# A change to a kernel

A Trainium2 kernel in raw Bass. Each change is traced through the code before it is run; then its result is given, and at the end why.

## The inputs

From the reference program:

~~~python
kernel_name = 'mk_perceiver_d2_seqx_r8_900b1e'
~~~

The reference program's inputs, by name, type and shape:

~~~text
x: float32 [16, 32, 256]
ctx_2048: float32 [16, 512, 256]
mask_BxS2_ik0: int32 [16, 512]
L0_xattn_wq: float32 [256, 256]
L0_xattn_bq: float32 [256]
L0_xattn_wkv: float32 [512, 256]
L0_xattn_bkv: float32 [512]
L0_xattn_wp: float32 [256, 256]
L0_xattn_bp: float32 [256]
L0_attn_Wq: float32 [256, 2048]
L0_attn_Wk: float32 [256, 2048]
L0_attn_Wv: float32 [256, 2048]
L0_attn_Wo: float32 [2048, 256]
L0_attn_lambda_q1: float32 [64]
L0_attn_lambda_k1: float32 [64]
L0_attn_lambda_q2: float32 [64]
L0_attn_lambda_k2: float32 [64]
L0_attn_gn_weight: float32 [2048]
L0_attn_gn_bias: float32 [2048]
L0_ffn_w_gating: float32 [2, 256, 1024]
L0_ffn_w_linear: float32 [1024, 256]
L1_xattn_Wq: float32 [256, 256]
L1_xattn_bq: float32 [256]
L1_xattn_Wk: float32 [256, 256]
L1_xattn_bk: float32 [256]
L1_xattn_Wv: float32 [256, 256]
L1_xattn_bv: float32 [256]
L1_xattn_Wo: float32 [256, 256]
L1_xattn_bo: float32 [256]
L1_xattn_ln_gamma: float32 [256]
L1_xattn_ln_beta: float32 [256]
L1_xattn_residual_scale: float32 []
L1_attn_wq_down: float32 [256, 192]
L1_attn_q_norm_w: float32 [192]
L1_attn_wq_up: float32 [192, 2048]
L1_attn_wq_rope: float32 [192, 1024]
L1_attn_wkv_down: float32 [256, 64]
L1_attn_kv_norm_w: float32 [64]
L1_attn_wkv_up: float32 [64, 4096]
L1_attn_wk_rope: float32 [256, 64]
L1_attn_wo: float32 [2048, 256]
L1_ffn_w_fc: float32 [1024, 256]
L1_ffn_w_proj: float32 [256, 1024]
~~~

## The kernel

This version passes the check below. Parts that the changes do not touch are left out, as marked.

~~~python
import concourse.bass as bass
from concourse import mybir
from contextlib import ExitStack
F32 = mybir.dt.float32
BF16 = mybir.dt.bfloat16
FP8 = mybir.dt.float8e4
I32 = mybir.dt.int32
U32 = mybir.dt.uint32
U16 = mybir.dt.uint16
ALU = mybir.AluOpType
ACT = mybir.ActivationFunctionType
AX = mybir.AxisListType
P = 128
NB = 16
SQ = 32
D = 256
NC = D // P
ROWS = NB * SQ
# ... lines 19 to 25 left out
G = H // HG
# ... lines 27 to 33 left out
def wait(eng, sem, value):
    if isinstance(value, int) and value <= 0:
        return
    eng.wait_ge(sem, value)
class Chain:
    def __init__(self, eng, sem):
        self.eng, self.sem, self.n = eng, sem, 0
    def link(self, ins):
        self.n += 1
        ins.then_inc(self.sem, 1)
        self.eng.wait_ge(self.sem, self.n)
    def mark(self, ins):
        self.n += 1
        ins.then_inc(self.sem, 1)
    def join(self, but=0):
        self.eng.wait_ge(self.sem, self.n - but)
# ... lines 50 to 90 left out
def norm_stats(nc, v, e, f, k, rows=None):
    ts = f.groups[k]
    n, a = len(ts), f.stats + 2 * ts[0]
    for t in ts:
        nc.vector.bn_stats(e.stats[:, t, :], rows(t) if rows else e.X[:, t, :]).then_inc(e.s_stats, 1)
# ... lines 96 to 99 left out
    cols = slice(ts[0], ts[-1] + 1)
    nc.vector.tensor_scalar(e.ve[:, cols], e.mv[:, cols, 1], EPS, None, ALU.add).then_inc(e.s_var, 1)
def norm_power(nc, g, e, f, k):
    cols = slice(f.groups[k][0], f.groups[k][-1] + 1)
    g.wait_ge(e.s_var, f.at + k + 1)
    nc.gpsimd.tensor_tensor(e.rstd[:, cols], e.ve[:, cols], e.neghalf[:, cols], ALU.pow).then_inc(e.s_rstd, 1)
def norm_rows(nc, v, e, f, k, signal=None, rows=None):
    v.wait_ge(e.s_rstd, f.at + k + 1)
    for t in f.groups[k]:
        nc.vector.tensor_scalar(e.Y[:, t, :], rows(t) if rows else e.X[:, t, :], e.mv[:, t, 0:1], e.rstd[:, t:t + 1],
                                ALU.subtract, ALU.mult).then_inc(e.s_y if signal is None else signal, 1)
def keep_busy(nc, e, bank, n):
    for _ in range(n):
        nc.tensor.matmul(bank[:, 0:P], e.ident, e.ident, start=True, stop=True)
# ... lines 114 to 121 left out
def norm_cols(nc, act, e, f, k, bank, dst, scale=None, saturate=None):
# ... lines 123 to 128 left out
def finish(nc, v, e, residual, f, done):
    for k in range(2):
# ... lines 131 to 133 left out
        if k:
            v.sem_inc(done, 1)
# ... lines 136 to 149 left out
def xattn(nc, e, take, sem, L0, d):
    nm, me = ("x0", X0) if L0 else ("x1", X1)
    f = e.fronts[me]
    after = e.fronts[me + 1] if me + 1 < e.stages else None
# ... lines 154 to 209 left out
    B = e.B
    U, S, O = (B[0], B[1]), (B[2], B[3], B[4], B[5]), (B[6], B[7])
    TOKENS, CHANNELS = B[2], O[0][:, D:2 * D]
    TURNB, OUTB, YB = O[1], O[0], O[1] if L0 else O[0]
# ... lines 214 to 222 left out
    def load_early(sp, n):
        cols = lambda a: a.rearrange("(c p) n -> p c n", p=P)
        sp.dma_start(wkv[:, :, 0:D], cols(d.wkT)).then_inc(s_wk, 16)
        load_ctx(sp, 0)
        sp.dma_start(wkv[:, :, D:2 * D], cols(d.wvT)).then_inc(s_kv_in, 16)
# ... lines 228 to 230 left out
    def load_rest(sp):
        cols = lambda a: a.rearrange("(c p) n -> p c n", p=P)
# ... lines 233 to 251 left out
    def separate(g, b):
        mask = e.headmask[:, HG:HG + 2] if L0 else e.headmask[:, 0:HG]
        wait(g, s_scores, 4 * (b + 1 - QBUFS))
        for h in range(NC):
            cols = qT[:, h, b * SQ:(b + 1) * SQ]
# ... lines 257 to 261 left out
    def pool(g):
# ... lines 263 to 274 left out
        for t in range(NT):
            nc.gpsimd.tensor_tensor(e.X[:, t, :], e.X[:, t, :], bo if L0 else bet, ALU.add).then_inc(s_xb, 1)
# ... lines 277 to 299 left out
    def unit_pe(pe, u):
# ... lines 301 to 304 left out
        wait(pe, s_ev[i % 2], 2 * b + i // 2)
# ... lines 306 to 323 left out
    def scores_rows(pe, b):
# ... lines 325 to 327 left out
        wait(pe, s_pT_act, 2 * b)
        wait(pe, s_pT_dve, 2 * b)
# ... lines 330 to 338 left out
    def scores_cols(pe, b, kp):
# ... lines 340 to 343 left out
        wait(pe, s_mx, 4 * b + 2 * kp - 2)
# ... lines 345 to 358 left out
    def values(pe, b, g):
        if L0:
            pe.wait_ge((s_pT_act, s_pT_dve)[g % 2], 2 * b + g // 2 + 1)
        if g == 0:
# ... lines 363 to 368 left out
            wait(pe, s_o, b - 1)
# ... lines 370 to 384 left out
    def turn_taken(pe, t):
# ... lines 386 to 388 left out
        for g in range(G):
            cols = TURNB[:, g * P:(g + 1) * P]
            if L0:
                cols = TURNB.rearrange("p (h r w) -> p h r w", h=NC, r=G)[:, :, g, :]
            last = nc.tensor.transpose(cols, oc[:, g, :], e.ident)
        last.then_inc(s_turned, 1)
    def turn_out(pe, t):
# ... lines 396 to 402 left out
        for c in range(NC):
            cols = slice(c * P, (c + 1) * P)
# ... lines 405 to 563 left out
    def exp_rows(act, b, g):
        act.wait_ge(s_mx, 4 * b + g + 1)
        wait(act, s_pT, 4 * (b - 1) + g + 1)
        nc.scalar.activation(pr[g], S[g], ACT.Exp, bias=nmx[:, g:g + 1]).then_inc(s_exp, 1)
    def exp_cols(act, b, k):
        act.wait_ge(s_mx, 4 * b + k // 2 * 2 + 2)
        if k == 0:
            wait(act, s_pv, 4 * (b - 1))
        nc.scalar.activation(pTk[b % 2][k], clip[k // 2][:, k % 2, :], ACT.Exp, bias=mb[:, b, k:k + 1],
                             scale=m01[:, b, k:k + 1]).then_inc(s_exp, 1)
    def copy_pT_act(act, b, g):
        act.wait_ge(s_pT, 4 * b + g + 1)
        wait(act, s_pv, 4 * (b - 1) + g + 1)
        nc.scalar.activation(pT[g].rearrange("p k q -> p (k q)"), S[g], ACT.Copy).then_inc(s_pT_act, 1)
    def take_out(act, b):
        act.wait_ge(s_pv, 4 * b + 4)
        u = b % BPT
        if u == 0:
            wait(act, s_turned, b // BPT)
        nc.scalar.activation(oc[:, :, u * SQ:(u + 1) * SQ], O[b % 2][:, 0:G * SQ].rearrange("p (g q) -> p g q", g=G),
                             ACT.Copy).then_inc(s_o, 1)
    def copy_out_cols(act, t):
# ... lines 586 to 588 left out
        wait(act, s_rows, t)
# ... lines 590 to 624 left out
    def act(act):
# ... lines 626 to 640 left out
        else:
            act.wait_ge(s_qT, 1)
            act.wait_ge(s_small, 1)
            nc.scalar.activation(qT[:, 0, :], B[4], ACT.Identity, bias=bs[:, 0:1], scale=DH ** -0.5).then_inc(s_qT_out, 1)
# ... lines 645 to 667 left out
    def maximum(v, b, g):
        v.wait_ge(s_scores, 4 * b + g + 1)
        nc.vector.tensor_reduce(nmx[:, g:g + 1], S[g], AX.X, ALU.max, negate=True).then_inc(s_mx, 1)
    def copy_pT_dve(v, b, g):
        v.wait_ge(s_pT, 4 * b + g + 1)
        wait(v, s_pv, 4 * (b - 1) + g + 1)
        nc.vector.tensor_copy(pT[g].rearrange("p k q -> p (k q)"), S[g]).then_inc(s_pT_dve, 1)
    def clip_cols(v, b, i):
        kp, r = i // 2, i % 2
        v.wait_ge(s_scores, 4 * b + i + 1)
        wait(v, s_exp, 4 * b + 2 * kp - 2)
# ... lines 679 to 681 left out
    def rows_ready(v, t):
# ... lines 683 to 689 left out
        else:
# ... lines 691 to 694 left out
            nc.vector.scalar_tensor_tensor(out=rc[:, 3, :], in0=rc[:, 2, :], scalar=1e-8, in1=o[:, :, DH],
                                           op0=ALU.add, op1=ALU.mult).then_inc(s_rc, 1)
# ... lines 697 to 703 left out
    def rows_whole(v, t):
# ... lines 705 to 707 left out
        if L0:
            e.ch.link(nc.vector.tensor_tensor(orow[:, t, :], orow[:, t, :], bv, ALU.add))
            whole_rows(nc, e.ch, orow[:, t:t + 1, :], 1, qx, whole[:, t:t + 1, :])
            v.sem_inc(s_or, 1)
        else:
            nc.vector.tensor_tensor(orow[:, t, :], orow[:, t, :], bv, ALU.add).then_inc(s_or, 1)
    def residual(v, t):
# ... lines 715 to 717 left out
        if L0:
# ... lines 719 to 721 left out
            nc.vector.tensor_tensor(e.X[:, t, :], orow[:, t, :], e.X[:, t, :], ALU.add).then_inc(s_res, 1)
        else:
            nc.vector.tensor_tensor(delta, OUTB[:, D:2 * D], bo, ALU.add).then_inc(s_res, 1)
    def delta_stats(v, t):
# ... lines 726 to 730 left out
        nc.vector.tensor_scalar(dve_, dmv[:, 1:2], rs2, EPS, ALU.mult, ALU.add).then_inc(s_dvar, 1)
    def delta_add(v, t):
# ... lines 733 to 736 left out
        e.ch.link(nc.vector.tensor_scalar(delta, delta, dmv[:, 0:1], drs, ALU.subtract, ALU.mult))
        e.ch.link(nc.vector.tensor_tensor(delta, delta, gam, ALU.mult))
        v.wait_ge(s_xb, t + 1)
        e.ch.link(nc.vector.tensor_tensor(e.X[:, t, :], e.X[:, t, :], delta, ALU.add))
# ... lines 741 to 784 left out
    def before_dve(v):
        v.wait_ge(s_w, 16 * n_weights)
        if not L0:
            e.ch.mark(nc.vector.tensor_scalar(m01, maski, 0.5, None, ALU.is_gt))
            e.ch.link(nc.vector.tensor_scalar(rs, rs, 0.0, 0.3, ALU.max, ALU.min))
            e.ch.mark(nc.vector.tensor_scalar(mb, m01, 50.0, -50.0, ALU.mult, ALU.add))
            e.ch.mark(nc.vector.tensor_tensor(rs2, rs, rs, ALU.mult))
            e.ch.join()
# ... lines 793 to 796 left out
    def dve(v, done):
        if L0:
# ... lines 799 to 804 left out
            e.ch.mark(nc.vector.tensor_copy(identb, e.ident))
            whole_rows(nc, e.ch, wq, NC, qq, wq8)
            v.sem_inc(s_wq, 1)
            e.ch.mark(nc.vector.tensor_scalar(swq, qq.s[:, 0:NC], DH ** -0.5, None, ALU.mult))
# ... lines 809 to 812 left out
            v.sem_inc(e.s_y, NT)
            v.wait_ge(s_wT, 1)
            nc.vector.tensor_copy(wqT.rearrange("p c n -> p (c n)"), B[2]).then_inc(s_wT_out, 1)
            whole_rows(nc, e.ch, wp, NC, qp, wp8)
            v.sem_inc(s_wq, 1)
            v.wait_ge(s_qT, 1)
            e.ch.link(nc.vector.tensor_copy(pr[0], TOKENS))
            for c in range(NC):
                v.wait_ge(s_qT, c + 1)
                nc.vector.scalar_tensor_tensor(out=qT[:, c, :], in0=B[4 + c], scalar=swq[:, c:c + 1], in1=pr[0],
                                               op0=ALU.mult, op1=ALU.mult).then_inc(s_small, 1)
            v.wait_ge(s_wT, 2)
            nc.vector.tensor_copy(wpT.rearrange("p c n -> p (c n)"), B[3]).then_inc(s_wT_out, 1)
            v.wait_ge(s_wT, 3)
            nc.vector.tensor_copy(swp, CHANNELS).then_inc(s_wT_out, 1)
        else:
            before_dve(v)
            v.wait_ge(s_qT, 2)
            nc.vector.tensor_scalar(qT[:, 1, :], B[5], bq[:, 1:2], DH ** -0.5, ALU.add, ALU.mult).then_inc(s_qT_out, 1)
# ... lines 832 to 836 left out
        last = NT - 1
# ... lines 838 to 850 left out
        v.sem_inc(done, 1)
# ... lines 852 to 861 left out
def attn(nc, e, take, sem, d):
    s_w = sem("a0_weights")
    f, after = e.fronts[A0], e.fronts[F0] if F0 < e.stages else None
# ... lines 865 to 872 left out
    wq, wk = ([take([P, NC, 2 * DV]) for _ in range(2)] for _ in range(2))
    gw, gb = take([P, H]), take([P, H])
    qT, kT = ([take([P, ROWS]) for _ in range(2)] for _ in range(2))
    va = [take([P, NT, 2 * DV]) for _ in range(2)]
    sc, ex = ([take([P, 2, NT, SQ]) for _ in range(2)] for _ in range(2))
    pr, mx, sm = take([P, NT, SQ]), take([P, 2, NT]), take([P, 2, NT])
    pT = [take([P, NT, 2 * SQ]) for _ in range(2)]
    gst, gve, grs = take([P, 2, 6]), take([P, NT]), [take([P, NT]) for _ in range(2)]
    nrm, oT = ([take([P, NT, DV]) for _ in range(2)] for _ in range(2))
    lv, lp, ls, le, nlam = take([P, 4, DA]), take([P, 2, DA]), take([P, 2]), take([P, 2]), take([P, 1])
    wmean = take([P, NC, 2])
    B = e.B
    PROJ, TB, ACC = (B[0], B[1]), B[5], (B[6], B[7])
    SC = e.psum[:, 2:4, 0:NT * SQ].rearrange("p c (t k) -> p c t k", t=NT)
    OB = e.psum[:, 2:4, P:3 * P]
    N_W = 7
    gw_scale = 1.0 - LAMBDA_INIT
    def load_early(sp):
        sp.dma_start(wv, d.L0_attn_Wv.rearrange("(c p) n -> p c n", p=P)).then_inc(s_wv, 16)
        for i, l in enumerate((d.L0_attn_lambda_q1, d.L0_attn_lambda_q2, d.L0_attn_lambda_k1, d.L0_attn_lambda_k2)):
# ... lines 893 to 903 left out
    def centre_dve(v, p):
# ... lines 905 to 907 left out
        nc.vector.tensor_reduce(wmean, w, AX.X, ALU.add).then_inc(s_centre, 1)
# ... lines 909 to 911 left out
        for c in range(NC):
            ins = nc.vector.tensor_tensor(w[:, c], w[:, c], wmean[:, c, :].unsqueeze(2).to_broadcast([P, 2, DV]), ALU.subtract)
            if c == NC - 1:
                ins.then_inc(s_centre, 1)
    def small_dve(v):
        v.wait_ge(s_small_in, 16 * 6)
        e.ch.link(nc.vector.tensor_tensor(lp, lv[:, 0:2, :], lv[:, 2:4, :], ALU.mult))
        nc.vector.tensor_reduce(ls, lp, AX.X, ALU.add).then_inc(s_lam, 1)
        e.ch.mark(nc.vector.tensor_scalar(gw, gw, gw_scale, None, ALU.mult))
        e.ch.link(nc.vector.tensor_scalar(gb, gb, gw_scale, None, ALU.mult))
        v.sem_inc(s_lam, 1)
# ... lines 923 to 937 left out
    def home(g):
        return (B[0], B[1], B[4], B[5])[g] if g < EARLY else PROJ[g % 2]
    def project_part(pe, g, cols):
        w, f = (wq, wk)[g % 2][0], slice(g // 2 * DV, (g // 2 + 1) * DV)
        for c in range(NC):
            last = nc.tensor.matmul(home(g)[:, cols], w[:, c, f], e.yT[:, c, cols], start=(c == 0), stop=(c == NC - 1))
        return last
    def project_early(pe, *numbers):
        pe.wait_ge(s_w_in[0], 32)
        for g in range(*numbers):
            project_part(pe, g, slice(0, HEAD))
    def project(pe, g):
# ... lines 950 to 952 left out
        wait(pe, s_qkv, g - 1 if g >= EARLY + 2 else g - EARLY + 1)
        bank = PROJ[g % 2]
        if j < 4:
            if j == 0:
                pe.wait_ge(s_w_in[p % 2], 32 * (p // 2 + 1))
            w, f = (wq, wk)[j % 2][p % 2], slice(j // 2 * DV, (j // 2 + 1) * DV)
# ... lines 959 to 968 left out
    def scores(pe, h):
        u = h % 2
        pe.wait_ge(s_qkv, 6 * (h // 2) + 2 * u + 2)
        wait(pe, s_sub, h)
        wait(pe, s_var, h - 1)
        for t in range(NT):
            for c in range(2):
                a = slice(DA * c, DA * c + DA)
                for k in range(BPT):
                    r = slice(t * P + k * SQ, t * P + (k + 1) * SQ)
                    last = nc.tensor.matmul(B[2 + c][k * SQ:(k + 1) * SQ, t * SQ:(t + 1) * SQ], qT[u][a, r], kT[u][a, r],
                                            start=True, stop=True)
        last.then_inc(s_scores, 1)
    def values(pe, h):
# ... lines 983 to 985 left out
        wait(pe, s_norm, h)
        pe.wait_ge(s_sub, min(h + 2, H))
        for t in range(NT):
            for r in range(2):
                a, q = slice(64 * r, 64 * r + 64), slice(t % 2 * 64, t % 2 * 64 + 64)
# ... lines 991 to 993 left out
    def turn(pe, h):
        pe.wait_ge(s_norm, h + 1)
        wait(pe, s_oT, h)
# ... lines 997 to 999 left out
    def out_rows(pe, h):
        pe.wait_ge(s_oT, h + 1)
        for t in range(NT):
            ins = nc.tensor.matmul(ACC[t // 2][:, (t % 2) * D:(t % 2 + 1) * D], oT[h % 2][:, t, :], wo[:, h, :],
# ... lines 1004 to 1009 left out
    def pe(pe):
        pe.wait_ge(e.s_yT_out, f.all)
        for g in range(EARLY):
            project_part(pe, g, slice(HEAD, ROWS)).then_inc(s_proj, 1)
# ... lines 1014 to 1040 left out
    def copy_projected(act, g):
# ... lines 1042 to 1045 left out
        if j < 4:
            wait(act, s_scores, 2 * p + j // 2 - 1)
            dst = (qT, kT)[j % 2][j // 2]
        else:
            wait(act, s_pv, 2 * p - 2)
            dst = va[p % 2][:, 2 * j - 8:2 * j - 6, :].rearrange("p t f -> p (t f)")
        nc.scalar.activation(dst, home(g), ACT.Copy).then_inc(s_qkv, 1)
    def copy_oT(act, h):
        act.wait_ge(s_turn, h + 1)
        wait(act, s_rows, 2 * (h - 1))
        nc.scalar.activation(oT[h % 2].rearrange("p t (r x) -> p r t x", r=2),
                             TB.rearrange("p (r t x) -> p r t x", r=2, t=NT), ACT.Identity,
                             bias=gb[:, h:h + 1], scale=gw[:, h:h + 1]).then_inc(s_oT, 1)
    def act(act):
# ... lines 1060 to 1062 left out
        for h in range(H):
            g = 3 * h + 2
            act.wait_ge(s_sub, h + 1)
            nc.scalar.activation(ex[h % 2], sc[h % 2], ACT.Exp, scale=DA ** -0.5).then_inc(s_exp, 1)
# ... lines 1067 to 1080 left out
    def statistics(v, h):
# ... lines 1082 to 1086 left out
        wait(v, s_rstd, h)
        m2 = gst.rearrange("p a (t k) -> p (a t) k", t=2)[:, :, 2]
        nc.vector.tensor_scalar(gve, m2, 1.0 / DV, EPS, ALU.mult, ALU.add).then_inc(s_var, 1)
    def normalise(v, h):
        v.wait_ge(s_rstd, h + 1)
        wait(v, s_turn, h - 1)
# ... lines 1093 to 1096 left out
    def softmax_top(v, h):
        u = h % 2
        v.wait_ge(s_scores, h + 1)
        nc.vector.tensor_reduce(mx, SC, AX.X, ALU.max).then_inc(s_soft, 1)
        v.wait_ge(s_soft, 5 * h + 1)
        nc.vector.tensor_tensor(sc[u], SC, mx.unsqueeze(3).to_broadcast([P, 2, NT, SQ]), ALU.subtract).then_inc(s_sub, 1)
    over_keys = lambda x: x.rearrange("p c t -> p (c t)").unsqueeze(2).to_broadcast([P, 2 * NT, SQ])
    flat = lambda x: x.rearrange("p c t k -> p (c t) k")
    def softmax_rest(v, h):
        u = h % 2
        v.wait_ge(s_exp, h + 1)
        nc.vector.tensor_reduce(sm, ex[u], AX.X, ALU.add).then_inc(s_soft, 1)
# ... lines 1109 to 1115 left out
        nc.vector.tensor_tensor(pr, ex[u][:, 0, :, :], ex[u][:, 1, :, :], ALU.add).then_inc(s_pr, 1)
        v.wait_ge(s_pr, h + 1)
        wait(v, s_pv, h - 1)
# ... lines 1119 to 1121 left out
    def dve(v, done):
        v.wait_ge(s_lamexp, 1)
        e.ch.link(nc.vector.tensor_tensor(nlam, le[:, 1:2], le[:, 0:1], ALU.subtract))
        e.ch.link(nc.vector.tensor_scalar(nlam, nlam, LAMBDA_INIT, None, ALU.subtract))
# ... lines 1126 to 1136 left out
        def residual(t):
            v.wait_ge(s_rows, 2 * (H - 1) + t // 2 + 1)
            return nc.vector.tensor_tensor(e.X[:, t, :], ACC[t // 2][:, (t % 2) * D:(t % 2 + 1) * D], e.X[:, t, :], ALU.add)
# ... lines 1140 to 1142 left out
E4M3_MIN = 2.0 ** -6
E4M3_SHIFT = 1.5 * 2.0 ** 20
def round_e4m3_f32(nc, ch, z, step, out):
    ch.link(nc.vector.tensor_scalar(step.bitcast(U32), z.bitcast(U32), 0x7F800000, None, ALU.bitwise_and))
    ch.link(nc.vector.tensor_scalar(step, step, E4M3_MIN, E4M3_SHIFT, ALU.max, ALU.mult))
    ch.link(nc.vector.tensor_tensor(z, z, step, ALU.add))
    return nc.vector.tensor_tensor(out, z, step, ALU.subtract)
HID = 1024
HT = HID // P
def ffn0(nc, e, take, sem, d):
    f, after = e.fronts[F0], e.fronts[X1] if X1 < e.stages else None
    s_w, s_w8, s_gate, s_up, s_gate_bf, s_gelu, s_up_bf, s_prod, s_act, s_rows = (
        sem(f"f0_{n}") for n in ("weights", "w8", "gate", "up", "gate_bf16", "gelu", "up_bf16", "product", "acts", "out_rows"))
    wg, wl = take([P, 2, NC, HID]), take([P, HT, D])
    wg8, wl8 = take([P, 2, NC, HID], FP8), take([P, HT, D], FP8)
    y8 = take([P, NC, ROWS], FP8)
    gb, gl, ub = ([take([P, ROWS], BF16) for _ in range(2)] for _ in range(3))
    acts = take([P, HT, ROWS], BF16)
# ... lines 1161 to 1164 left out
    B = e.B
    TB, ACC = (B[4], B[5]), (B[6], B[7])
# ... lines 1167 to 1170 left out
    def cast_act(act, k):
        if k == 4:
            act.wait_ge(s_w, 32)
        for n in {4 + i: (i,) for i in range(8)}.get(k, ()):
            part = slice(512 * n, 512 * n + 512)
            nc.scalar.activation(flat(wg8)[:, part], flat(wg)[:, part], ACT.Copy, saturate=False).then_inc(s_w8, 1)
        for n in {11: (0,), 12: (1,), 13: (2,), 14: (3,)}.get(k, ()):
            part = slice(2 * n, 2 * n + 2)
# ... lines 1179 to 1185 left out
    def gate_up(pe, h):
        if h >= HT:
            return
        for j, (signal, used) in enumerate(((s_gate, s_gate_bf), (s_up, s_up_bf))):
            wait(pe, used, h - 1)
            bank = B[2 + 2 * (h % 2) + j]
            for c in range(NC):
                last = nc.tensor.matmul(bank, wg8[:, j, c, h * P:(h + 1) * P], y8[:, c, :],
                                        start=(c == 0), stop=(c == NC - 1))
            last.then_inc(signal, 1)
    def out_rows(pe, h):
        pe.wait_ge(s_act, h + 1)
        for t in range(NT):
            ins = nc.tensor.matmul(ACC[t // 2][:, (t % 2) * D:(t % 2 + 1) * D], acts[:, h, t * P:(t + 1) * P], wl8[:, h, :],
                                   start=(h == 0 and t % 2 == 0), stop=(h == HT - 1 and t % 2 == 1))
# ... lines 1201 to 1204 left out
    def pe(pe):
# ... lines 1206 to 1212 left out
        for h in range(HT):
# ... lines 1214 to 1218 left out
        for h in range(HT - 2, HT):
            for u in units(17 - HT + h):
# ... lines 1221 to 1224 left out
    def act(act):
        for u in units(6):
            e.phases[X1].unit_act(act, u)
        for k in range(2):
            norm_cols(nc, act, e, f, k, TB[k], y8, saturate=False)
        for h in range(HT):
            act.wait_ge(s_gate, h + 1)
            nc.scalar.activation(gb[h % 2], B[2 + 2 * (h % 2)], ACT.Copy).then_inc(s_gate_bf, 1)
            act.wait_ge(s_up, h + 1)
            wait(act, s_prod, h - 1)
            nc.scalar.activation(ub[h % 2], B[3 + 2 * (h % 2)], ACT.Copy).then_inc(s_up_bf, 1)
            act.wait_ge(s_gate_bf, h + 1)
            nc.scalar.activation(gl[h % 2], gb[h % 2], ACT.Gelu_apprx_tanh).then_inc(s_gelu, 1)
            for u in units(7 + h):
                e.phases[X1].unit_act(act, u)
        for u in units(15, 16, 17, 18, 19):
            e.phases[X1].unit_act(act, u)
    def dve(v, done):
        for h in range(HT):
            a, step, shifted = acts[:, h, :], steps[h % 2], shifts[h % 2]
            v.wait_ge(s_up_bf, h + 1)
            v.wait_ge(s_gelu, h + 1)
            nc.vector.tensor_tensor(a, gl[h % 2], ub[h % 2], ALU.mult).then_inc(s_prod, 1)
            v.wait_ge(s_prod, h + 1)
            e.ch.link(nc.vector.tensor_scalar(step.bitcast(U16), a.bitcast(U16), 0x7F80, None, ALU.bitwise_and))
            e.ch.link(nc.vector.tensor_scalar(step, step, E4M3_MIN, E4M3_SHIFT, ALU.max, ALU.mult))
            e.ch.link(nc.vector.tensor_tensor(shifted, a, step, ALU.add))
            nc.vector.tensor_tensor(a, shifted, step, ALU.subtract).then_inc(s_act, 1)
        for k in range(2):
            v.wait_ge(s_rows, 2 * (HT - 1) + k + 1)
            e.ch.mark(nc.vector.tensor_copy(rows16[:, 2 * k:2 * k + 2, :].rearrange("p t n -> p (t n)"), ACC[k]))
        e.ch.join()
        finish(nc, v, e, lambda t: nc.vector.tensor_tensor(e.X[:, t, :], e.X[:, t, :], rows16[:, t, :], ALU.add), after, done)
    return Named(load=load, pool=pool, pe=pe, act=act, dve=dve, cast_act=cast_act)
RMAX = bass.bass_isa.ReduceOp.max
FP8_MAX = 448.0
HALF_MIN = E4M3_MIN
HALF_SHIFT = 1.5 * 2.0 ** 13
def ffn1(nc, e, take, sem, d):
    f = e.fronts[F1]
    s_w, s_m, s_all, s_h, s_relu, s_y8, s_scale, s_top, s_z, s_h8, s_rows, s_final = (
        sem(f"f1_{n}") for n in ("weights", "max", "all_max", "hidden", "relu", "y8", "scale", "hidden_max",
                                 "scaled", "hidden8", "out_rows", "final"))
    s_kept = sem("f1_x_kept")
    wf, wp = take([P, NC, HID], segment=0), take([P, HT, D], segment=0)
    wf8, wp8 = take([P, NC, HID], BF16, segment=0), take([P, HT, D], BF16, segment=0)
    wide = lambda *a, **k: take(*a, segment=1, **k)
    wstep = take([P, 512], segment=0)
    wmx, mx, amax, scale, inv, both = (take([P, 4], segment=0) for _ in range(6))
    step = wide([P, 2, NC, 2 * P])
    z1 = wide([P, NC, ROWS])
    y8 = wide([P, NC, ROWS], BF16)
    hid = wide([P, HT, ROWS])
    high8 = z1.rearrange("p c n -> p (c n)").bitcast(FP8).rearrange("p (h n) -> p h n", h=HT)
# ... lines 1279 to 1287 stand in the diff
        sp.dma_start(wf, d.L1_ffn_w_fcT.rearrange("(c p) n -> p c n", p=P)).then_inc(s_w, 16)
        sp.dma_start(wp, d.L1_ffn_w_projT.rearrange("(c p) n -> p c n", p=P)).then_inc(s_w, 16)
    def make_scale(v, i):
        e.ch.link(nc.vector.tensor_scalar(scale[:, i:i + 1], amax[:, i:i + 1], 1.0 / FP8_MAX, 1e-6, ALU.mult, ALU.max))
        e.ch.link(nc.vector.reciprocal(inv[:, i:i + 1], scale[:, i:i + 1]))
    def weights_dve(v, k):
        if k == 0:
            v.wait_ge(s_w, 32)
        if k < 4:
            w = flat((wf, wp)[k // 2])[:, k % 2 * 1024:k % 2 * 1024 + 1024]
            e.ch.link(nc.vector.tensor_reduce(wmx[:, k:k + 1], w, AX.X, ALU.max, apply_absolute_value=True))
            if k == 3:
                for i in range(2):
                    e.ch.mark(nc.vector.tensor_tensor(mx[:, F_ + i:F_ + i + 1], wmx[:, 2 * i:2 * i + 1],
                                                      wmx[:, 2 * i + 1:2 * i + 2], ALU.max))
                e.ch.join()
                v.sem_inc(s_m, 1)
        elif 6 <= k < 14:
            i, a = (k - 6) // 4, (k - 6) % 4 * 512
            if k == 6:
                v.wait_ge(s_all, 1)
                make_scale(v, F_), make_scale(v, P_)
            w = flat((wf, wp)[i])[:, a:a + 512]
            e.ch.link(nc.vector.tensor_scalar(w, w, inv[:, F_ + i:F_ + i + 1], None, ALU.mult))
            e.ch.link(round_e4m3_f32(nc, e.ch, w, wstep, flat((wf8, wp8)[i])[:, a:a + 512]))
    def weights_pool(g):
        g.wait_ge(s_m, 1)
        nc.gpsimd.partition_all_reduce(amax[:, F_:F_ + 2], mx[:, F_:F_ + 2], P, RMAX).then_inc(s_all, 1)
    def pool(g):
        pass
    def top_pe(pe, i):
        pe.wait_ge(s_m, 2 + i)
        nc.tensor.transpose(TOP[i][:, 0:P], spread, e.ident).then_inc(s_all, 1)
    def pe(pe):
        keep_busy(nc, e, B[3], 5)
        for k in range(2):
            norm_turn(nc, pe, e, f, k, B[k])
# ... lines 1325 to 1340 stand in the diff
                    continue
                pe.wait_ge(s_h8, max(2 * h, 1) if part is high8 else min(2 * h + 1, 2 * HT))
                for t in range(NT):
                    ins = nc.tensor.matmul(ACC[t // 2][:, (t % 2) * D:(t % 2 + 1) * D], part[:, i, t * P:(t + 1) * P], wp8[:, i, :],
                                           start=(first and t % 2 == 0), stop=(final and t % 2 == 1))
                    if final and t % 2:
                        ins.then_inc(s_rows, 1)
    def act(act):
        for k in range(2):
            act.wait_ge(e.s_y, f.y + 2 * k + 2)
            nc.scalar.activation(flat(e.X[:, 2 * k:2 * k + 2, :]), ACC[k], ACT.Copy).then_inc(s_kept, 1)
# ... lines 1352 to 1362 stand in the diff
    def all_max(v, i):
        nc.vector.tensor_copy(spread, mx[:, i:i + 1].to_broadcast([P, P])).then_inc(s_m, 1)
        n = 0 if i == X_ else 1
# ... lines 1366 to 1389 stand in the diff
            v.wait_ge(e.s_y, f.y + 2 * k + 2)
            e.ch.mark(nc.vector.tensor_reduce(hmx[:, k:k + 1], flat(e.Y[:, 2 * k:2 * k + 2, :]), AX.X, ALU.max,
                                              apply_absolute_value=True))
        e.ch.join()
# ... lines 1394 to 1413 stand in the diff
                                                 in1=scale[:, P_:P_ + 1], op0=ALU.mult, op1=ALU.mult))
        for h in range(HT + 1):
            if h < HT:
                u = h % 3
                v.wait_ge(s_z, h + 1)
                nc.vector.tensor_scalar(high8[:, h, :], z[u], HALF_MIN, None, ALU.max, saturate=False).then_inc(s_h8, 1)
                wait(v, s_h8, 2 * h - 3)
                e.ch.mark(nc.vector.tensor_scalar(low[u], z[u], HALF_MIN, HALF_SHIFT, ALU.min, ALU.add))
            if h:
                u = (h - 1) % 3
                e.ch.join(1 if h < HT else 0)
                nc.vector.tensor_scalar(low8[:, h - 1, :], low[u], HALF_SHIFT + HALF_MIN, None, ALU.subtract).then_inc(s_h8, 1)
        for t in range(NT):
            v.wait_ge(s_rows, t // 2 + 1)
            v.wait_ge(s_kept, 2)
            nc.vector.scalar_tensor_tensor(out=e.X[:, t, :], in0=ACC[t // 2][:, (t % 2) * D:(t % 2 + 1) * D],
                                           scalar=both[:, 1:2], in1=e.X[:, t, :], op0=ALU.mult, op1=ALU.add)\
              .then_inc(s_final, 1)
        v.sem_inc(done, 1)
    def store(sp, out):
        for t in range(NT):
            sp.wait_ge(s_final, t + 1)
            sp.dma_start(out[t * P:(t + 1) * P, :], e.X[:, t, :]).then_inc(e.s_done, 16)
    return Named(load=load, pool=pool, pe=pe, act=act, dve=dve, weights_dve=weights_dve, weights_pool=weights_pool, store=store)
NOPE, ROPE, VDIM = 128, 64, 128
HR = ROPE // 2
QR, KR = 192, 64
QR1 = QR - P
DW = QR + KR + 3 * ROPE
MLA_EPS = 1e-6
def mla(nc, e, take, sem, d):
    f, after = e.fronts[M1], e.fronts[F1] if F1 < e.stages else None
    (s_w, s_head_in, s_down, s_sq, s_ms, s_rms, s_lat, s_cols, s_qc_act, s_qc_dve, s_kv_act, s_kv_dve, s_mask) = (
        sem(f"m1_{n}") for n in ("weights", "heads_in", "down", "squares", "mean_sq", "rms", "latent_rows", "latent_cols",
                                 "qcT_act", "qcT_dve", "kvT_act", "kvT_dve", "mask"))
    (s_prep, s_wf, s_q, s_rope, s_scores, s_sub, s_exp, s_soft, s_pr, s_pT, s_pv, s_oT, s_rows) = (
        sem(f"m1_{n}") for n in ("fold", "fold_act", "queries", "rope", "scores", "sub", "exp", "softmax",
                                 "probs", "pT", "pv", "oT", "out_rows"))
    early = lambda shape, dt=F32: take(shape, dt, segment=None)
    late = lambda shape, dt=F32: take(shape, dt, segment=2)
    heads = early([P, H * (QR + 2 * KR + D)])
# ... lines 1455 to 1469 left out
    both, turned = ([[place(4 * u + 2 * k + i) for i in range(2)] for u in range(3)] for k in range(2))
    oT = [place(12 + u) for u in range(2)]
    sc, ex = ([late([P, 2, NT, SQ]) for _ in range(2)] for _ in range(2))
    pr, mx, sm = late([P, 2, NT, 2, SQ]), late([P, 2, NT]), late([P, 2, NT])
    smp = late([P, 2 * NT, 2])
    pT = [late([P, 2, NT, 2 * SQ]) for _ in range(2)]
    B = e.B
    FOLD, DOWN, QB, ACC = (B[0], B[1]), (B[2], B[3], B[4], B[5]), (B[0], B[1], B[5]), (B[6], B[7])
    HEAD, LAST = (0, 1, 2), (NT - 1,)
    head, last = slice(0, LAST[0] * P), slice(LAST[0] * P, ROWS)
    LAT = ([B[i][:, head] for i in (7, 6, 2, 3)],
           [B[i][:, a * P:(a + 1) * P] for i, a in ((5, 0), (0, 0), (5, 1), (0, 1))])
    OB = e.psum[:, 2:4, 0:2 * P]
    SC = B[4][:, 0:2 * NT * SQ].rearrange("p (c t k) -> p c t k", c=2, t=NT)
    N_W, N_HEADS = 13, 9
    SCALE = (NOPE + ROPE) ** -0.5
    half = lambda r: slice(64 * r, 64 * r + 64)
    def load(sp):
        cols = lambda a: a.rearrange("(c p) n -> p c n", p=P)
        rope_of = lambda i: d.wq_rope_halves[P:QR, :].rearrange("p (j i w) -> p i j w", i=2, w=ROPE)[:, i]
        loads = [(wd[:, :, 0:QR], cols(d.L1_attn_wq_down)), (wd[:, :, QR:QR + KR], cols(d.L1_attn_wkv_down)),
                 (wd[:, :, QR + KR:], cols(d.wk_rope_turned)),
# ... lines 1492 to 1503 left out
    def load_heads(sp, k):
        n = slice(k * H // 2, (k + 1) * H // 2)
# ... lines 1506 to 1508 left out
    def load_out(sp, k):
        n = slice(k * H // 2, (k + 1) * H // 2)
        sp.dma_start(wo[:, n, :], d.L1_attn_wo.rearrange("(h p) n -> p h n", p=P)[:, n, :]).then_inc(s_head_in, 16)
    def mean_power(g, ts):
        at = slice(ts[0], ts[-1] + 1)
# ... lines 1514 to 1524 left out
    def fold_bank(j):
        return FOLD[j % 2] if j < PAIRS - 1 else B[4]
    def fold(pe, j):
# ... lines 1528 to 1530 left out
        wait(pe, s_wf, 3 * min(j - 1, PAIRS - 3))
# ... lines 1532 to 1559 left out
    def turn_latents(pe, ts):
        k = 0 if ts is HEAD else 1
        pe.wait_ge(s_lat, k + 1)
        for t in ts:
            r = slice((t - ts[0]) * P, (t - ts[0] + 1) * P)
# ... lines 1565 to 1570 left out
    def queries(pe, j, i):
        n = 2 * j + i
        if i < 2:
            wait(pe, s_rope, 2 * (n - 2))
# ... lines 1575 to 1580 left out
    def scores(pe, j):
        u = j % 3
        pe.wait_ge(s_rope, 4 * j + 4)
        wait(pe, s_sub, j)
        nc.tensor.matmul(B[4][:, 0:2 * NT * SQ], identm[half(0), 0, :],
                         identm[half(0), 1, :].unsqueeze(1).to_broadcast([64, 2, NT * SQ]), start=True, stop=False)
        for t in range(NT):
            for i, rows in enumerate((slice(0, P), half(1))):
                for c in range(2):
                    for k in range(BPT):
                        r = slice(t * P + k * SQ, t * P + (k + 1) * SQ)
                        last = nc.tensor.matmul(SC[k * SQ:(k + 1) * SQ, c, t, :],
                                                (both, turned)[i][u][c][rows, r], kT[rows, i, r],
                                                start=False, stop=(i == 1 and t == NT - 1 and c == 1))
        last.then_inc(s_scores, 1)
    def values(pe, j):
        u = j % 2
        pe.wait_ge(s_pT, j + 1)
        wait(pe, s_oT, j)
# ... lines 1600 to 1605 left out
    def out_rows(pe, j, *banks):
        pe.wait_ge(s_oT, j + 1)
        for k in banks:
            for t in range(2 * k, 2 * k + 2):
                last = nc.tensor.matmul(ACC[k][:, (t % 2) * D:(t % 2 + 1) * D], oT[j % 2][:, t * P:(t + 1) * P], wvo[:, j, :],
                                        start=(j == 0 and t % 2 == 0), stop=(j == PAIRS - 1 and t % 2 == 1))
            last.then_inc(s_rows, 1)
    def add_rows(pe, k):
        if after:
            for t in (2 * k, 2 * k + 1):
                nc.tensor.matmul(e.ACC[k][:, (t % 2) * D:(t % 2 + 1) * D], e.ident, e.X[:, t, :], start=False, stop=False)
# ... lines 1617 to 1650 left out
    def squares(act, t):
        act.wait_ge(s_down, t + 1)
        for i, (a, b) in enumerate(((0, QR), (QR, QR + KR))):
# ... lines 1654 to 1665 left out
    def copy_latents(act, k):
        act.wait_ge(s_cols, k + 1)
        cols = (head, last)[k]
        nc.scalar.activation(qcT[:, 0, cols], LAT[k][0], ACT.Identity, scale=qnw[:, 0:1]).then_inc(s_qc_act, 1)
        nc.scalar.activation(kT[:, 0, cols], LAT[k][2], ACT.Identity, scale=vhalf).then_inc(s_kv_act, 1)
    def copy_oT(act, j):
        act.wait_ge(s_pv, j + 1)
        wait(act, s_rows, 2 * (j - 1))
        nc.scalar.activation(oT[j % 2].rearrange("p (t r x) -> p r t x", r=2, x=64),
                             OB.rearrange("p r (t x) -> p r t x", x=64), ACT.Identity, scale=vvec).then_inc(s_oT, 1)
    def act(act):
# ... lines 1677 to 1680 left out
        for j in range(PAIRS):
            act.wait_ge(s_sub, j + 1)
            nc.scalar.activation(ex[j % 2], sc[j % 2], ACT.Exp, scale=SCALE).then_inc(s_exp, 1)
# ... lines 1684 to 1686 left out
    def rotate(v, j, i):
# ... lines 1688 to 1691 left out
        wait(v, s_scores, j - 2)
        blocks = lambda x: x.rearrange("p (n q) -> p n q", q=SQ)
        for k, rows in enumerate((slice(0, P), half(1))):
            w = rows.stop - rows.start
            nc.vector.tensor_tensor(blocks((both, turned)[k][j % 3][i][rows]), blocks(QB[n % 3][rows]),
                                    rope[rows, k, :].unsqueeze(1).to_broadcast([w, NB, SQ]), ALU.mult).then_inc(s_rope, 1)
    def softmax(v, j):
# ... lines 1699 to 1702 left out
        nc.vector.tensor_reduce(mx, SC, AX.X, ALU.max).then_inc(s_soft, 1)
        v.wait_ge(s_soft, 4 * j + 1)
        nc.vector.tensor_tensor(sc[u], SC, over_keys(mx), ALU.subtract).then_inc(s_sub, 1)
        v.wait_ge(s_exp, j + 1)
        nc.vector.tensor_reduce(sm, ex[u], AX.X, ALU.add).then_inc(s_soft, 1)
# ... lines 1708 to 1717 left out
        wait(v, s_pv, j - 1)
# ... lines 1719 to 1721 left out
    def rope_rows(v, ts):
        n, at = len(ts), slice(ts[0], ts[-1] + 1)
        v.wait_ge(s_sq, 2 * (ts[-1] + 1))
        for dst, table, a in ((t1, cosr, QR + KR), (t2, sinr, QR + KR + ROPE)):
            e.ch.mark(nc.vector.tensor_tensor(dst[:, at, :], e.psum[:, 2 + ts[0]:3 + ts[-1], a:a + 2 * ROPE],
                                              table.unsqueeze(1).to_broadcast([P, n, 2 * ROPE]), ALU.mult))
        e.ch.join()
        e.ch.mark(nc.vector.tensor_tensor(krow[:, at, KR:], t1[:, at, :], t2[:, at, :], ALU.add))
    def mean_squares(v, ts):
        at = slice(ts[0], ts[-1] + 1)
        v.wait_ge(s_sq, 2 * (ts[-1] + 1))
        for i, n in enumerate((QR, KR)):
            e.ch.mark(nc.vector.tensor_scalar(ms[:, at, i], ss[:, at, i], 1.0 / n, MLA_EPS, ALU.mult, ALU.add))
        e.ch.join()
        v.sem_inc(s_ms, 1)
    def latent_rows(v, ts):
        n, at = len(ts), slice(ts[0], ts[-1] + 1)
        v.wait_ge(s_rms, 1 if ts is HEAD else 2)
        e.ch.mark(nc.vector.tensor_tensor(qc[:, at, :], e.psum[:, 2 + ts[0]:3 + ts[-1], 0:QR],
                                          rr[:, at, 0].unsqueeze(2).to_broadcast([P, n, QR]), ALU.mult))
        e.ch.mark(nc.vector.tensor_tensor(krow[:, at, 0:KR], e.psum[:, 2 + ts[0]:3 + ts[-1], QR:QR + KR],
# ... lines 1743 to 1753 left out
    def turned_latents(v, k):
        v.wait_ge(s_cols, k + 1)
        cols = (head, last)[k]
        nc.vector.tensor_scalar(qcT[:, 1, cols], LAT[k][1], qnw[:, 1:2], None, ALU.mult).then_inc(s_qc_dve, 1)
        nc.vector.tensor_copy(kT[:, 1, cols], LAT[k][3]).then_inc(s_kv_dve, 1)
    def dve(v, done):
        rope_rows(v, (1, 2))
        e.ch.join()
        v.sem_inc(s_lat, 1)
# ... lines 1763 to 1765 left out
        e.ch.join()
        v.sem_inc(s_lat, 1)
# ... lines 1768 to 1773 left out
        if after:
            for k in range(2):
                v.wait_ge(s_rows, 2 * (PAIRS - 1) + k + 1)
                if k:
                    v.sem_inc(done, 1)
                norm_stats(nc, v, e, after, k, e.sums)
            return
        def residual(t):
            v.wait_ge(s_rows, 2 * (PAIRS - 1) + t // 2 + 1)
            return nc.vector.tensor_tensor(e.X[:, t, :], ACC[t // 2][:, (t % 2) * D:(t % 2 + 1) * D], e.X[:, t, :], ALU.add)
# ... lines 1784 to 1786 left out
def first_busy(nc, e, bank, n):
    for _ in range(n):
        nc.tensor.matmul(bank, e.neghalf[:, 0:1].to_broadcast([P, P]), e.neghalf[:, 0:1].to_broadcast([P, 512]),
                         start=True, stop=True)
def build(nc, d, out, stages=6):
    with ExitStack() as ctx:
        def sb(name, shape, dt=F32):
            return ctx.enter_context(nc.sbuf_tensor(name, shape, dt))
        def sem(name):
            return ctx.enter_context(nc.semaphore(name))
        psum = ctx.enter_context(nc.psum_tensor("psum", [P, 8, 512], F32))
        arena = sb("arena", [P, WORDS])
        neghalf, warm = sb("neg_half", [P, 2 * NT]), sb("act_warm", [P, 2 * NT])[:, :]
        e = Named(
            X=sb("x_rows", [P, NT, D])[:, :, :], Y=sb("y_rows", [P, NT, D])[:, :, :],
# ... lines 1802 to 1808 left out
            psum=psum, B=[psum[:, i, :] for i in range(8)], ACC=(psum[:, 6, :], psum[:, 7, :]),
            sums=lambda t: psum[:, 6 + t // 2, (t % 2) * D:(t % 2 + 1) * D], stages=stages, fronts=[Front(i) for i in range(6)])
# ... lines 1811 to 1814 left out
        for i, make in enumerate(PHASES[:stages]):
            phases.append(make(nc, e, Arena(arena, *REGIONS[i]).take, sem, d))
# ... lines 1817 to 1820 left out
        def _(sp):
            phases[X0].load_early(sp, 1)
            sp.dma_start(e.X, d.x.rearrange("(t p) d -> p t d", p=P)).then_inc(s_x, 16)
# ... lines 1824 to 1867 left out
            else:
                sp.wait_ge(done[-1], 1)
                sp.dma_start(out.rearrange("(t p) d -> p t d", p=P), e.X).then_inc(e.s_done, 16)
                sp.wait_ge(e.s_done, 16)
        @block.gpsimd
        def _(g):
            nc.gpsimd.memset(e.neghalf2, -0.5).then_inc(s_half, 1)
            g.wait_ge(s_half, 1)
            for i, phase in enumerate(phases):
# ... lines 1877 to 1880 left out
        def _(pe):
            pe.wait_ge(s_half, 1)
            first_busy(nc, e, e.B[5], 3)
            for i, phase in enumerate(phases):
# ... lines 1885 to 1888 left out
        def _(act):
            act.wait_ge(s_half, 1)
            nc.scalar.activation(warm, e.neghalf2, ACT.Identity)
            for i, phase in enumerate(phases):
# ... lines 1893 to 1896 left out
        def _(v):
            e["ch"] = Chain(v, s_chain)
            v.wait_ge(s_x, 16)
            for i, phase in enumerate(phases):
# ... lines 1901 to 1956 left out
~~~

## The check

Each version is built for the chip and then run in the instruction-level simulator with its race detector on. The run must end, and the outputs must be finite and agree with the reference within bounds. A version can fail by a data race, a semaphore race, a deadlock, NaN or inf, wrong values, a read of memory that it has not written, or a refusal by the build. The simulator fills memory that was never written with NaN and refuses most reads of bytes that still belong to an earlier tile. The race detector takes semaphore waits and drains, with what follows from them, as order. Queue order serves between TensorE's matmuls and transposes, except in the row-tile case below; on another engine it does not order a compute instruction's write after an earlier compute instruction's read, whatever the distance. It also counts as data races, when nothing orders them, two engines on one PSUM bank and 32-partition quadrant, reads included; two matmuls from different row tiles of one tiling mode into one bank and quadrant; and two Pool instructions in which different Q7 cores both read or both write the same 16 partitions, the cores being counted from each operand's start partition. A wait on an engine's compute instruction covers its earlier compute instructions. Most reads of SBUF or PSUM bytes last written under another tensor's name are refused, padding included.

## Change 1, to the kernel above

~~~diff
--- before.py
+++ after.py
@@ -1279,9 +1279,16 @@
     low8 = wide([P, HT, ROWS], BF16)
     z = [wide([P, ROWS]) for _ in range(3)]
     low = [wide([P, ROWS]) for _ in range(3)]
-    hmx, spread = wide([P, HT]), wide([P, P])
+    hmx, toroot, spread = wide([P, HT // 2]), wide([P, 1]), wide([P, P])
     B = e.B
-    TOP, ACC = (B[2], B[0]), (B[6], B[7])
+    TOP, ACC = (B[2], B[2]), (B[6], B[7])
+    HALF = 2 * P
+    HB = (B[2], B[3], B[4], B[5], B[0], B[1], B[6], B[7])
+    READ_FIRST = HT // 2
+    PAIR = (e.psum[:, 2:4, :], e.psum[:, 4:6, :], e.psum[:, 0:2, :], e.psum[:, 6:8, :])
+    def hidden(q):
+        k, m = divmod(q, HT // 2)
+        return hid[:, 2 * m:2 * m + 2, k * HALF:(k + 1) * HALF]
     X_, F_, P_, H_ = 0, 1, 2, 3
     flat = lambda a: a.rearrange("p a n -> p (a n)")
     def load(sp):
@@ -1325,16 +1332,20 @@
             keep_busy(nc, e, B[3], 1)
         top_pe(pe, 0)
         keep_busy(nc, e, B[3], 20)
-        pe.wait_ge(s_y8, 1)
-        for h in range(HT):
-            wait(pe, s_relu, h - 3)
-            wait(pe, s_top, h - 3)
-            for c in range(NC):
-                last = nc.tensor.matmul(B[2 + h % 4], wf8[:, c, h * P:(h + 1) * P], y8[:, c, :],
-                                        start=(c == 0), stop=(c == NC - 1))
+        pe.wait_ge(s_kept, 2)
+        for q in range(HT):
+            k, m = divmod(q, HT // 2)
+            pe.wait_ge(s_y8, k + 1)
+            for i in range(2):
+                h = 2 * m + i
+                for c in range(NC):
+                    last = nc.tensor.matmul(HB[q][:, i * HALF:(i + 1) * HALF], wf8[:, c, h * P:(h + 1) * P],
+                                            y8[:, c, k * HALF:(k + 1) * HALF], start=(c == 0), stop=(c == NC - 1))
             last.then_inc(s_h, 1)
+        pe.wait_ge(s_relu, READ_FIRST)
+        pe.wait_ge(s_top, READ_FIRST // 2)
         top_pe(pe, 1)
-        keep_busy(nc, e, B[1], 9)
+        keep_busy(nc, e, HB[1], 9)
         for h in range(HT + 1):
             for part, i, first, final in ((high8, h, h == 0, False), (low8, h - 1, False, h == HT)):
                 if not 0 <= i < HT:
@@ -1352,11 +1363,14 @@
         act.wait_ge(s_scale, 1)
         for k in range(2):
             norm_cols(nc, act, e, f, k, B[k], z1, scale=inv[:, X_:X_ + 1])
-        for h in range(HT):
-            act.wait_ge(s_h, h + 1)
-            act.wait_ge(s_top, h + 1)
-            nc.scalar.activation(hid[:, h, :], B[2 + h % 4], ACT.Relu, scale=both[:, 0:1]).then_inc(s_relu, 1)
         act.wait_ge(s_scale, 2)
+        for q in range(HT):
+            act.wait_ge(s_h, q + 1)
+            if q >= READ_FIRST:
+                act.wait_ge(s_top, q // 2 + 1)
+            nc.scalar.activation(hidden(q), HB[q].rearrange("p (i n) -> p i n", i=2), ACT.Relu, scale=both[:, 0:1])\
+              .then_inc(s_relu, 1)
+        act.wait_ge(s_scale, 3)
         for h in range(HT):
             wait(act, s_h8, 2 * h - 3)
             nc.scalar.activation(z[h % 3], hid[:, h, :], ACT.Square, scale=both[:, 2:3]).then_inc(s_z, 1)
@@ -1366,24 +1380,14 @@
         v.wait_ge(s_all, 2 + n)
         e.ch.link(nc.vector.tensor_reduce(amax[:, i:i + 1], TOP[n][:, 0:P], AX.X, ALU.max))
     def round_rows(v):
-        parts = []
         for k in range(2):
-            cols = slice(k * 2 * P, (k + 1) * 2 * P)
-            parts.append((z1[:, :, cols], step[:, k], y8[:, :, cols]))
-        for k, (x, st, _) in enumerate(parts):
+            cols = slice(k * HALF, (k + 1) * HALF)
+            x, st = z1[:, :, cols], step[:, k]
             v.wait_ge(e.s_yT_out, f.at + k + 1)
-            e.ch.mark(nc.vector.tensor_scalar(st.bitcast(U32), x.bitcast(U32), 0x7F800000, None, ALU.bitwise_and))
-        for x, st, _ in parts:
-            e.ch.join(1)
-            e.ch.mark(nc.vector.tensor_scalar(st, st, E4M3_MIN, E4M3_SHIFT, ALU.max, ALU.mult))
-        for x, st, _ in parts:
-            e.ch.join(1)
-            e.ch.mark(nc.vector.tensor_tensor(x, x, st, ALU.add))
-        for x, st, y in parts:
-            e.ch.join(1)
-            e.ch.mark(nc.vector.tensor_tensor(y, x, st, ALU.subtract))
-        e.ch.join()
-        v.sem_inc(s_y8, 1)
+            e.ch.link(nc.vector.tensor_scalar(st.bitcast(U32), x.bitcast(U32), 0x7F800000, None, ALU.bitwise_and))
+            e.ch.link(nc.vector.tensor_scalar(st, st, E4M3_MIN, E4M3_SHIFT, ALU.max, ALU.mult))
+            e.ch.link(nc.vector.tensor_tensor(x, x, st, ALU.add))
+            nc.vector.tensor_tensor(y8[:, :, cols], x, st, ALU.subtract).then_inc(s_y8, 1)
     def dve(v, done):
         for k in range(2):
             norm_rows(nc, v, e, f, k, rows=e.sums)
@@ -1394,20 +1398,25 @@
         e.ch.link(nc.vector.tensor_tensor(mx[:, X_:X_ + 1], hmx[:, 0:1], hmx[:, 1:2], ALU.max))
         all_max(v, X_)
         make_scale(v, X_)
-        e.ch.link(nc.vector.tensor_tensor(both[:, 0:1], scale[:, X_:X_ + 1], scale[:, F_:F_ + 1], ALU.mult))
         v.sem_inc(s_scale, 1)
+        nc.vector.tensor_tensor(both[:, 0:1], scale[:, X_:X_ + 1], scale[:, F_:F_ + 1], ALU.mult).then_inc(s_scale, 1)
         round_rows(v)
-        for h in range(HT):
-            v.wait_ge(s_h, h + 1)
-            nc.vector.tensor_reduce(hmx[:, h:h + 1], B[2 + h % 4], AX.X, ALU.max).then_inc(s_top, 1)
-        v.wait_ge(s_top, HT)
+        v.wait_ge(s_scale, 2)
+        e.ch.link(nc.vector.tensor_scalar(toroot, both[:, 0:1], (2.0 / FP8_MAX) ** 0.5, None, ALU.mult))
+        for j in range(HT // 2):
+            if j < READ_FIRST // 2:
+                v.wait_ge(s_relu, 2 * j + 2)
+            else:
+                v.wait_ge(s_h, 2 * j + 2)
+            nc.vector.tensor_reduce(hmx[:, j:j + 1], PAIR[j], AX.XY, ALU.max).then_inc(s_top, 1)
+        v.wait_ge(s_top, HT // 2)
         e.ch.link(nc.vector.tensor_reduce(mx[:, H_:H_ + 1], hmx, AX.X, ALU.max))
         all_max(v, H_)
         a, root = amax[:, H_:H_ + 1], both[:, 2:3]
-        e.ch.link(nc.vector.tensor_scalar(a, a, 0.0, both[:, 0:1], ALU.max, ALU.mult))
-        e.ch.link(nc.vector.tensor_scalar(root, a, (2.0 / FP8_MAX) ** 0.5, (2.0 * 1e-6) ** 0.5, ALU.mult, ALU.max))
+        e.ch.link(nc.vector.tensor_scalar(root, a, toroot, (2.0 * 1e-6) ** 0.5, ALU.mult, ALU.max))
         e.ch.link(nc.vector.reciprocal(root, root))
         v.sem_inc(s_scale, 1)
+        e.ch.link(nc.vector.tensor_scalar(a, a, 0.0, both[:, 0:1], ALU.max, ALU.mult))
         e.ch.link(nc.vector.tensor_tensor(a, a, a, ALU.mult))
         e.ch.link(nc.vector.tensor_scalar(scale[:, H_:H_ + 1], a, 1.0 / FP8_MAX, 1e-6, ALU.mult, ALU.max))
         e.ch.mark(nc.vector.scalar_tensor_tensor(out=both[:, 1:2], in0=scale[:, H_:H_ + 1], scalar=2.0,
~~~

### Trace

1. The hunks in order.
 - Allocation: `hmx` shrinks from 8 to 4 words, `toroot` adds 1, `TOP` becomes (B2, B2). `HB` = B2, B3, B4, B5, B0, B1, B6, B7; `PAIR` groups them as (2,3), (4,5), (0,1), (6,7). `hidden(q)` is a [P, 2, 256] block of `hid`.
 - PE: waits `s_kept` 2, then for each q waits `s_y8` k+1 and runs four matmuls into `HB[q]`. Then it waits `s_relu` 4 and `s_top` 2 before `top_pe(pe, 1)`; `keep_busy` goes to B3.
 - ACT: Relu per q, gated by `s_scale` 2, `s_h`, and for q >= 4 `s_top`; the Squares wait for `s_scale` 3.
 - DVE `round_rows`: done half by half, two increments of `s_y8`.
 - DVE `dve`: `s_scale` now has three steps, four pair reductions over `AX.XY`, and the root is computed through `toroot`.

2. Allocation. `hmx` and `toroot` take 5 words where 8 stood, so nothing grows. `toroot` is written by its linked `tensor_scalar` before the root reads it. `hmx` columns 0 and 1 are written by `hmx[:, k:k + 1]` before the X maximum, and columns 0..3 by the pair loop, with `v.wait_ge(s_top, HT // 2)` = 4 before they are reduced.

3. Hidden blocks. q=0: k=0, m=0, so h=0,1 with columns 0..255. q=3: m=3, h=6,7. q=4: k=1, m=0, h=0,1 with columns 256..511. q=7: h=6,7. All of `hid` is covered once. Each bank gets two consecutive groups of 256 fp32 columns. Does the second `start=(c == 0)` damage the first half? The Trainium skill's PSUM page says that `first_mm` clears bits over the bank but not data. The first group has already had its c=1 matmul, so its values stay.

4. PSUM before the first hidden writes. B2 held the first TOP; DVE read it in a linked reduce before `round_rows`, so `s_y8` >= 1 orders it. B0 and B1 were read by ACT in `norm_cols`; DVE waits `e.s_yT_out` f.at+2 before the second half, and PE waits `s_y8` 2 at q=4. B6 and B7 were read by ACT's two copies, and `pe.wait_ge(s_kept, 2)` covers both; DVE's earlier `norm_rows` reads precede those copies through `e.s_y`.

5. Two readers of each bank. For q=0,1 ACT reads B2 and B3, then DVE waits `s_relu` 2 for pair 0. For pair 1 it waits 4, after q=2,3. For pair 2, DVE waits `s_h` 6 and reads B0, B1; ACT at q=4,5 waits `s_top` 3. For pair 3, DVE waits `s_h` 8; ACT at q=6,7 waits `s_top` 4. So the readers alternate without overlap. There is no cycle either: DVE's waits past j=1 are on PE alone, and PE's eight blocks need neither relu nor top.

6. The second TOP in B2. PE waits `s_relu` 4 and `s_top` 2, so both readers of B2 and B3 are done. `keep_busy` into B3 does not touch B2 while DVE reads it. `s_m` reaches 3 and `s_all` 3 as the waits `2 + i` and `2 + n` require. `spread` is rewritten only after DVE had waited `s_all` 2.

7. `s_scale`. The plain increment gives 1. The completion of `both[:, 0:1]` gives 2, and DVE itself waits for 2 before reading it. The last increment gives 3 after the linked reciprocal. All come from DVE in order, the last behind DVE's own wait for 2, so no wait can be met by the wrong one. The values agree: max(a·both0·c, floor) is what the old two lines gave, negative a included because the floor is positive. `a` is rewritten only after the linked root.

8. `round_rows`. Steps within a half are linked. The unlinked `y8` subtract writes its own half and signals `s_y8`. `high8` aliases `z1`; the read of `z1` by the second subtract is finished through `s_y8` 2, PE, and DVE's `s_h` 8.

9. `hid`, from ACT's Relu to ACT's Square. Square h=0 is `nc.scalar.activation(z[h % 3], hid[:, h, :], ACT.Square, ...)` and reads all 512 columns of row 0. These come from q=0 and q=4. Which wait shows that q=4 has completed? It raises `s_relu` to 5. The waits on `s_relu` are DVE's 2 and 4 and PE's 4; none asks for 5 or more. ACT's `act.wait_ge(s_scale, 3)` follows from DVE, which waited `s_relu` 4, `s_h` 8, its own `s_top` 4, and PE's TOP. PE too knows of only four relus. So `s_scale` 3 brings back relus q=0..3 only.

10. Is Square h=0 covered otherwise? Its own wait is `wait(act, s_h8, 2 * h - 3)` = -3, which `wait` drops; h=1 gives -1, also dropped. h=2 gives 1: `s_h8` 1 needs `s_z` 1, and a wait on Square 0 covers the earlier ACT instructions, so h=2..7 are ordered. Squares 0 and 1 read columns 256..511 written by q=4 with no semaphore between. Relus 5, 6, 7 stand between them in the queue.

11. Did the removed code have this gap? There, PE's `wait(pe, s_relu, h - 3)` reached 4 at h=7, before `s_h` 8, which DVE waited for before `s_scale` 2. So relus h=0..3 were known complete, and Squares 0 and 1 read just rows 0 and 1. The old order covered exactly what was needed; the new split by columns puts half of those rows in q=4, outside the four.

12. Does queue order serve on ACT? Under the check it serves between TensorE's matmuls and transposes, except in the row-tile case; otherwise semaphore waits and drains count. The Trainium skill's VectorE page warns that a same-engine read after a write needs a semaphore, though it also reports one intervening DVE op removing the stale read on silicon. For ACT at a distance of three, the Trainium skill does not say, so some doubt about the detector remains.

13. The output matmuls. PE's first ACC write waits `s_h8` 1, which follows `s_z` 1 and so covers relus 6 and 7 on B6 and B7; DVE's pair 3 read is earlier on the chain. That place holds.

14. Weighing. PSUM hand-over, semaphore counts, values and shapes all close. The one open place is the read of `hid[:, 0:2, 256:512]` by Squares 0 and 1 after Relu q=4, with no wait on `s_relu` beyond 4. The missing order is the same on every schedule, so a data race on `hid` is the expected first failure. If the detector accepts ACT's queue order for a read after a write at that distance, the version would pass.

Verdict before the run: it fails with a data race (chance of passing: 29 in 100).

### Result

The version failed with a data race.

~~~text
RaceCondition: Single-core race (core 0)
READ(arena) without proper synchronization with prior op WRITE(arena) which is Activation instruction #480, but this READ is only synchronized with Activation instructions through #479.
Prior Instruction I-7627 : ACT Activation wait:S[f1_hidden_max]>=3 out=[dt.float32@arena_set+29316:[[49400, 128], [512, 2], [1, 256]]] in=[dt.float32@psum_set:[[4096, 128], [1, 512]], 0, dt.float32@arena_set+49132:[[49400, 128], [1, 1]], 0] func=ActivationFunctionType.Relu  update:S[f1_relu]++1
Current Instruction I-7638 : ACT Activation wait:S[f1_scale]>=3 out=[dt.float32@arena_set+35204:[[49400, 128], [1, 512]]] in=[dt.float32@arena_set+29060:[[49400, 128], [1, 512]], 0, dt.float32@arena_set+49134:[[49400, 128], [1, 1]], 0] func=ActivationFunctionType.Square  update:S[f1_scaled]++1
~~~

## Trying a fix

Step 9 found this. I-7627, Activation #480, waits `f1_hidden_max` 3 and writes rows 0 and 1 from +29316, which is 29060 + 256, so it is Relu q=4. I-7638 is Square h=0, reading 512 words from +29060; its `f1_scale` 3 brings Relus only through #479, q=3.

~~~diff
--- before.py
+++ after.py
@@ -1372,4 +1372,5 @@
               .then_inc(s_relu, 1)
         act.wait_ge(s_scale, 3)
+        act.wait_ge(s_relu, HT)
         for h in range(HT):
             wait(act, s_h8, 2 * h - 3)
~~~

`s_relu` gets one increment per Relu, so it reaches exactly HT = 8, and all eight Relus stand before the new wait in ACT's program. The wait therefore cannot deadlock, and it orders every block of `hid` before Squares 0 and 1, the two that no `s_h8` wait covered. No allocation or other count changes. Bank hand-over and the `s_scale` steps close on paper, so what remains is a fault that this message hid. Chance of passing: 90 in 100.

The patched version passed the check.

The run confirms that `act.wait_ge(s_relu, HT)` closes the reported race and that nothing else in this check fails; the patched version was not run on a chip. It cures the fault, for Square 1 as well. Squares 0 and 1 need a count of 5; asking for 8 makes them wait for Relus q=5..7 too, which this fault did not require. The split by halves stays whole, and the printed lines show no other place to mend.

## Why change 1 failed

The check takes semaphore waits and drains, with what follows from them, as order, and between compute instructions it takes queue order only for TensorE's matmuls and transposes, except in the row-tile case, so ACT's queue does not order this read. Before the change, PE's wait protected it, as step 11 says.

On a chip the harm is unclear: the Trainium skill's VectorE page saw stale reads between consecutive instructions, and one VectorE instruction between removed them; here three Relus intervene.

The trace in hindsight. The prediction of a data race was right, and steps 9 and 10 decided it. The message confirms Square 0; the gap at Square 1 rests on the code.

Step 11 has one false phrase, "covered exactly what was needed": the old wait covered rows 0..3, while the two Squares without an effective `s_h8` wait needed rows 0 and 1, so it covered two rows more.

The doubt in step 12, whether the detector accepts ACT's queue order across three instructions, is settled: it does not. With the one added wait the patched version passed, which bears out step 14's finding of a single open place as far as this check goes. What a chip does at that distance remains open.

To carry over. When a change re-cuts the blocks that a producer writes, recount which producer instructions each later read now needs, a read on the producer's own engine included, and compare that with the highest count that the waits reaching the reader prove.
